# A change to a kernel

A Trainium2 kernel in Tile for eight cores. Each change is traced through the code before it is run; then its result is given, and at the end why.

## The kernel

This version passes the check below.

~~~python
import contextlib
import ml_dtypes
import numpy as np
import concourse.bass as bass
import concourse.tile as tile
from concourse import mybir
BF = mybir.dt.bfloat16
F32 = mybir.dt.float32
AF = mybir.ActivationFunctionType
OP = mybir.AluOpType
AX = mybir.AxisListType.X
P = 128
H = 16
DH = 8
NEG = -30000.0
NK = 154
DUM = (4, 4, 0, 0)
LEAD = 3
LEAD0 = 0
VU = 14
WARM = (2, 1, 0, 9, 2, 1, 3, 0, 1, 4, 1)
SPLIT = (0, 3, 6, 9, 12, 15, 16)
NCH = 20
EXP = 16
def input_shard_spec():
    return {
        "x": ("core_a", None, None),
        "ctx_1024": ("core_a", None, None),
    }
def _tables():
    idx = np.arange(P)
    ident = (idx[:, None] == idx[None, :]).astype(np.float32)
    tok = 8 * (idx % 64 // 4) + 4 * (idx // 64) + idx % 4
    perm = (idx[:, None] == tok[None, :]).astype(np.float32)
    le = (tok[:, None] <= tok[None, :]).astype(np.float32)
    gt = (tok[:, None] > tok[None, :]).astype(np.float32)
    neg = np.where(tok[None, :] < tok[:, None], NEG, 0.0)
    block = (idx[:, None] // DH == (np.arange(256)[None, :] // 16)).astype(np.float32)
    ones = np.ones((P, P), np.float32)
    tail = np.zeros((P, 4), np.float32)
    own = np.zeros((P, NCH, 2), np.float32)
    for c in range(NCH):
        for a in range(2):
            own[:, c, a] = (P * c + idx) // NK == (P * c) // NK + a
    hm = (idx[:, None] // DH == np.arange(H)[None, :]).astype(np.float32)
    had = np.array([[1.0]])
    while had.shape[0] < P:
        had = np.block([[had, had], [had, -had]])
    msel = np.repeat((idx[:, None] % DH == np.arange(DH)[None, :]).astype(np.float32), 16, axis=1)
    per = np.zeros((P, 8, 7), np.float32)
    for core in range(8):
        for j in range(3):
            live = j < core % 4
            per[:, core, j] = 1.0 if live else 0.0
            per[:, core, 4 + j] = 0.0 if live else NEG
    off = np.where((idx[:, None] < DH) & (idx[None, :] % DH != idx[:, None]), NEG, 0.0)
    bf = np.concatenate([ident, le, gt, neg, block, ones, off, msel, ones / P, tail, hm, per.reshape(P, 56), had, own.reshape(P, 2 * NCH), -ident, perm], axis=1).astype(ml_dtypes.bfloat16)
    rowsel = (idx[:, None] % DH == np.arange(DH)[None, :]).astype(np.float32)
    hmask = (idx[:, None] // DH == np.arange(H)[None, :]).astype(np.float32)
    fp = np.concatenate([rowsel, hmask, ident], axis=1).astype(np.float32)
    return bf, fp
def kernel(tc, ins, outs):
    nc = tc.nc
    V, S, G, T, SP = nc.vector, nc.scalar, nc.gpsimd, nc.tensor, nc.sync
    bf_np, fp_np = _tables()
    bfd = nc.inline_tensor(bf_np, name="tab_bf")
    fpd = nc.inline_tensor(fp_np, name="tab_fp")
    out = outs[0]
    with contextlib.ExitStack() as es:
        sb = es.enter_context(tc.sbuf_pool(name="sb", bufs=1))
        wk_ = es.enter_context(tc.sbuf_pool(name="wk", bufs=3))
        pp = es.enter_context(tc.psum_pool(name="pp", bufs=6))
        es.enter_context(nc.allow_low_precision(reason="bf16 products are summed in fp32 or are bf16 by design"))
        es.enter_context(nc.allow_non_contiguous_dma(reason="small strided parameter loads"))
        def bank(dtype=F32):
            return pp.tile([P, 512 if dtype == F32 else 1024], dtype, name="bank", tag="bank")
        with tc.manual_schedule(engines={V.engine, S.engine, T.engine, G.engine}):
            res = _layer(nc, tc, es, ins, (bfd, fpd), sb, wk_, bank)
            NG = 2
            every = [sb.tile([P, 4 * P], BF, name=f"every{g}") for g in range(NG)]
            with tc.collective(replica_groups=[list(range(8))], shared_outs=[t_[:] for t_ in every], sems=NG) as cc:
                for g in range(NG):
                    cc.remote_dma_broadcast_einops(every[g][:], res[64 * g : 64 * g + 64], remote_sem=cc.sems[g], repeat="R (a b) f -> S (R a) (b f)", sizes={"b": 4})
                for g in range(NG):
                    cc.wait_inc(cc.sems[g], 16, acquire=[every[g][:]])
        of = out[:, :, :].rearrange("b s d -> (b s d)").rearrange("(p g f) -> g p f", p=P, g=NG)
        for g in range(NG):
            SP.dma_start(out=of[g], in_=every[g][:])
def _layer(nc, tc, es, ins, tabs, sb, wk_, bank):
        V, S, G, T, SP = nc.vector, nc.scalar, nc.gpsimd, nc.tensor, nc.sync
        bfd, fpd = tabs
        xall = sb.tile([P, 4, P], BF, name="xall")
        xo = sb.tile([P, P], BF, name="xo")
        wall = sb.tile([P, 424], BF, name="wall")
        tb = sb.tile([P, 1356], BF, name="tb")
        idt = sb.tile([P, P], BF, name="idt")
        tf = sb.tile([P, 152], F32, name="tf")
        ident = tb[:, 0:128]
        le = tb[:, 128:256]
        gt = tb[:, 256:384]
        negm = tb[:, 384:512]
        block = tb[:, 512:768]
        ones = tb[:, 768:896]
        off = tb[0:8, 896:1024]
        avg = tb[:, 1152:1280]
        msel = tb[:, 1024:1152]
        hmb = tb[:, 1284:1300]
        rowsel = tf[:, 0:8]
        hmask = tf[:, 8:24]
        identf = tf[:, 24:152]
        xb = ins["x"][0]
        hadm = sb.tile([P, 2 * P + 2 * NCH], BF, name="hadm")
        had = hadm[:, 0:P]
        own = hadm[:, P : P + 2 * NCH]
        nident = hadm[:, P + 2 * NCH :]
        wz = sb.tile([P, 512], BF, name="wz")
        V.memset(wz[:], 0.0)
        S.preload_act_table_set("natural_log_exp_and_others")
        pec = T.partition_id() % 4
        delta = sb.tile([P, H], BF, name="delta")
        lamp = sb.tile([P, P], BF, name="lamp")
        gw2 = sb.tile([8, P], BF, name="gw2")
        SP.dma_start(out=xall[:], in_=xb.rearrange("(c p) d -> p c d", p=P))
        S.dma_start(out=idt[:], in_=bfd[:, 1612 + 2 * NCH : 1740 + 2 * NCH])
        SP.dma_start(out=wall[:, 384:400], in_=ins["L0_attn_Wf"][:, :])
        SP.dma_start(out=wall[:, 400:416], in_=ins["L0_attn_Wbet"][:, :])
        S.dma_start(out=tb[:, 1152:1356], in_=bfd[:, 1152:1356])
        G.dma_start(out=lamp[:], in_=ins["L0_attn_lamb_params"][:].rearrange("(o n) -> o n", o=1).broadcast_to([P, P]))
        G.dma_start(out=delta[:], in_=ins["L0_attn_delta"][:].rearrange("(o n) -> o n", o=1).broadcast_to([P, H]))
        S.dma_start(out=wall[:, 128:256], in_=ins["L0_attn_Wk"][:, :])
        SP.dma_start(out=wall[:, 256:384], in_=ins["L0_attn_Wv"][:, :])
        G.dma_start(out=wall[:, 0:128], in_=ins["L0_attn_Wq"][:, :])
        SP.dma_start(out=tb[:, 0:1152], in_=bfd[:, 0:1152])
        pid = SP.partition_id()
        w1T = [sb.tile([P, 4, 512], BF, name=f"w1T{e}") for e in range(4)]
        w2T = [sb.tile([P, 4, 512], BF, name=f"w2T{e}") for e in range(4)]
        def load_w1(e4):
            SP.dma_start_transpose(out=w1T[e4][:].rearrange("p e f -> p (e f)"), in_=ins["L0_ffn_w1"][4 * e4 : 4 * e4 + 4].rearrange("e f d -> (e f) d"))
        def load_w2(e4):
            SP.dma_start_transpose(out=w2T[e4][:], in_=ins["L0_ffn_w2"][4 * e4 : 4 * e4 + 4].rearrange("e d f -> (e d) f"))
        SP.dma_start(out=tf[:], in_=fpd[:, :])
        SP.dma_start(out=wall[:, 416:424], in_=ins["L0_attn_gate_w1"][:, :])
        SP.dma_start(out=gw2[:], in_=ins["L0_attn_gate_w2"][:, :])
        cx0 = sb.tile([P, P], BF, name="cx0")
        cx1 = sb.tile([26, P], BF, name="cx1")
        SP.dma_start(out=cx0[:], in_=ins["ctx_1024"][0][0:128, :])
        SP.dma_start(out=cx1[:], in_=ins["ctx_1024"][0][128:154, :])
        xw = sb.tile([P, 4, P], BF, name="xw")
        for n_, nm in ((1, "Wk"), (2, "Wv")):
            SP.dma_start(out=xw[:, n_], in_=ins["L0_xattn_" + nm][:, :])
        xbc = sb.tile([P, 3], BF, name="xbc")
        for n_, nm in ((1, "bk"), (2, "bv")):
            G.dma_start(out=xbc[:, n_ : n_ + 1], in_=ins["L0_xattn_" + nm][:].rearrange("(p o) -> p o", o=1))
        xr = xb[bass.ds((pid % 4) * P, P), :].rearrange("(a g b) d -> g a b d", g=2, b=4)
        for g in range(2):
            SP.dma_start(out=xo[64 * g : 64 * g + 64], in_=xr[g])
        for n_, nm in ((0, "Wq"), (3, "Wo")):
            SP.dma_start(out=xw[:, n_], in_=ins["L0_xattn_" + nm][:, :])
        Wo = sb.tile([P, P], BF, name="Wo")
        SP.dma_start(out=Wo[:], in_=ins["L0_attn_Wo"][:, :])
        nw = sb.tile([P, 1], BF, name="nw")
        SP.dma_start(out=nw[:], in_=ins["L0_attn_norm_weight"][:].rearrange("(p o) -> p o", o=1))
        bo = sb.tile([P, P], BF, name="bo")
        SP.dma_start(out=bo[:], in_=ins["L0_xattn_bo"][:].rearrange("(o n) -> o n", o=1).broadcast_to([P, P]))
        bqb = sb.tile([P, P], BF, name="bqb")
        SP.dma_start(out=bqb[:], in_=ins["L0_xattn_bq"][:].rearrange("(o n) -> o n", o=1).broadcast_to([P, P]))
        keys = sb.tile([16, P], BF, name="keys")
        rw = sb.tile([16, P], BF, name="rw")
        rb = sb.tile([16, 1], BF, name="rb")
        SP.dma_start(out=keys[:], in_=ins["L0_ffn_keys"][:, :])
        SP.dma_start(out=rw[:], in_=ins["L0_ffn_rw"][:, :])
        SP.dma_start(out=rb[:], in_=ins["L0_ffn_rb"][:].rearrange("(p o) -> p o", o=1))
        b2 = sb.tile([P, P], BF, name="b2")
        V.memset(b2[:], 0.0)
        SP.dma_start(out=b2[0:16], in_=ins["L0_ffn_b2"][:, :])
        SP.dma_start(out=hadm[:], in_=bfd[:, 1356 : 1612 + 2 * NCH])
        bo_c = sb.tile([P, 1], BF, name="bo_c")
        SP.dma_start(out=bo_c[:], in_=ins["L0_xattn_bo"][:].rearrange("(p o) -> p o", o=1))
        for e4 in range(4):
            load_w1(e4)
        for e4 in range(4):
            load_w2(e4)
        pev = V.partition_id()
        eps6 = sb.tile([P, 1], F32, name="eps6")
        eps5 = sb.tile([P, 1], F32, name="eps5")
        V.memset(eps6[:], 1e-6)
        V.memset(eps5[:], 1e-5)
        mhalf = sb.tile([P, 1], F32, name="mhalf")
        V.memset(mhalf[:], -0.5)
        onesf = sb.tile([16, P], F32, name="onesf")
        V.memset(onesf[:], 1.0)
        vt9 = sb.tile([P, NCH, 2, 9], BF, name="vt9")
        V.memset(vt9[:], 1.0)
        p1 = sb.tile([P, NCH * P], BF, name="p1")
        V.memset(p1[:, H * NK :], 0.0)
        lamd = sb.tile([P, 8, 8, 16], BF, name="lamd")
        V.memset(lamd[:], 0.0)
        sel0 = sb.tile([P, P], BF, name="sel0")
        V.memset(sel0[:], 0.0)
        V.memset(sel0[:, 0:1], 1.0 / P)
        s64 = sb.tile([P, P], BF, name="s64")
        V.memset(s64[:], 1.0 / 64)
        def warm(n, cols=512, after=None):
            wp = bank()
            lhs = wz[:, 0:128] if after is None else after
            for _ in range(n):
                T.matmul(wp[0 : lhs.shape[1], 0:cols], lhsT=lhs, rhs=wz[:, 0:cols], start=True, stop=True)
        warm(3)
        xT = sb.tile([P, 4, P], BF, name="xT")
        per = sb.tile([P, 7], BF, name="per")
        for k, eng in enumerate((V, S)):
            tp0 = bank()
            for c in (2 * k, 2 * k + 1):
                src = xall[:, c - 1] if c else xall[:].rearrange("p c d -> p (c d)")[:, bass.ds(pec * P, P)]
                T.matmul(tp0[:, 128 * (c % 2) : 128 * (c % 2) + 128], lhsT=src, rhs=idt[:], start=(c % 2 == 0), stop=(c % 2 == 1), skip_group_check=True)
            src = tp0[:, 0:256].rearrange("p (c t) -> p c t", c=2)
            if eng is V:
                V.tensor_copy(xT[:, 0:2], src)
                V.tensor_copy(per[:], tb[:, bass.ds(1300 + pev * 7, 7)])
            else:
                xt_tail = src
        warm(1)
        lam = sb.tile([P, P], F32, name="lam")
        lam2 = sb.tile([P, P], F32, name="lam2")
        S.activation(lam[:], lamp[:], AF.Abs)
        S.activation(lam[:], lam[:], AF.Exp, scale=-1.0)
        G.tensor_scalar(out=lam2[:], in0=lamp[:], scalar1=0.0, scalar2=0.25, op0=OP.max, op1=OP.add)
        S.activation(xT[:, 2:4], xt_tail, AF.Copy)
        S.activation(lam[:], lam[:], AF.Ln, bias=1.0)
        G.tensor_tensor(out=lam[:], in0=lam[:], in1=lam2[:], op=OP.add)
        lpd = lamd[:].rearrange("p h i j -> p h (i j)")[:, :, 0:128:17]
        G.tensor_copy(lpd, lam[:, 0:64].rearrange("p (h i) -> p h i", i=8))
        G.tensor_tensor(out=lpd[64:128], in0=lam[64:128, 0:64].rearrange("p (h i) -> p h i", i=8), in1=lpd[64:128], op=OP.subtract)
        kvpool = tc.psum_pool(name="kvp", bufs=1)
        kvc = kvpool.__enter__()
        kb_ = kvc.tile([P, 4, P], F32, name="kb_")
        vb_ = kvc.tile([P, 4, P], F32, name="vb_")
        zb = bank()
        z4 = zb[:, 0:128].rearrange("p (c n) -> p c n", c=4)
        for c in range(4):
            T.matmul(z4[:, c], lhsT=xT[:, c], rhs=wall[:, 384:416], start=(c == 0), stop=False, skip_group_check=True)
        T.matmul(z4[:, :, 0:16], lhsT=avg, rhs=delta[:].rearrange("p (o h) -> p o h", o=1).broadcast_to([P, 4, 16]), start=False, stop=True, skip_group_check=True)
        kTb = bank()
        ssb = bank()
        qb = ssb[:, 256:384]
        T.matmul(kTb[:], lhsT=wall[:, 128:256], rhs=xT[:].rearrange("p c t -> p (c t)"), start=True, stop=True)
        for c in range(4):
            T.matmul(kb_[:, c], lhsT=xT[:, c], rhs=wall[:, 128:256], start=(c == 0), stop=(c == 3), skip_group_check=True)
        for c in range(4):
            T.matmul(vb_[:, c], lhsT=xT[:, c], rhs=wall[:, 256:384], start=(c == 0), stop=(c == 3), skip_group_check=True)
        T.matmul(qb, lhsT=xT[:, 0], rhs=wall[:, 0:128], start=True, stop=True, skip_group_check=True)
        T.matmul(ssb[:, 128:256], lhsT=wall[:, 0:128], rhs=xT[:, 0], start=True, stop=True, skip_group_check=True)
        sqT = sb.tile([P, 5, P], BF, name="sqT")
        def norms(c0, c1):
            for c in range(c0, c1):
                T.matmul(ssb[:, 16 * c : 16 * c + 16], lhsT=sqT[:, c], rhs=hmb, start=True, stop=True, skip_group_check=True)
        az = sb.tile([P, 4, 32], F32, name="az")
        lnk = sb.tile([P, 5, 16], F32, name="lnk")
        kraw = sb.tile([P, 4, P], BF, name="kraw")
        kT3 = kTb[:].rearrange("p (c t) -> p c t", c=4)
        S.activation(az[:], z4, AF.Abs)
        S.activation(az[:], az[:], AF.Exp, scale=-1.0)
        S.activation(sqT[:, 0:2], kT3[:, 0:2], AF.Square)
        S.activation(az[:], az[:], AF.Ln, bias=1.0)
        S.activation(sqT[:, 2:4], kT3[:, 2:4], AF.Square)
        norms(0, 4)
        S.activation(lnk[:, 0:4], ssb[:, 0:64].rearrange("p (c h) -> p c h", c=4), AF.Ln, bias=eps6[:, 0:1])
        S.activation(kraw[:], kb_[:], AF.Copy)
        ls = sb.tile([P, 4, 32], F32, name="ls")
        V.scalar_tensor_tensor(out=ls[:], in0=z4, scalar=0.0, in1=az[:], op0=OP.min, op1=OP.subtract)
        mlf = sb.tile([P, 3, 16], BF, name="mlf")
        V.tensor_tensor(out=mlf[:], in0=ls[:, 1:4, 0:16], in1=per[:, 0:3].rearrange("p (c o) -> p c o", o=1).broadcast_to([P, 3, 16]), op=OP.mult)
        lbm = sb.tile([P, 4, 16], F32, name="lbm")
        G.tensor_tensor(out=lbm[:], in0=ls[:, :, 16:32], in1=per[:, 3:7].rearrange("p (c o) -> p c o", o=1).broadcast_to([P, 4, 16]), op=OP.add)
        L = sb.tile([P, H, P], BF, name="L")
        def lop(eng, h):
            if eng is S:
                S.activation(L[:, h], le, AF.Copy, scale=ls[:, 0, h : h + 1])
            elif eng is V:
                V.tensor_scalar(out=L[:, h], in0=le, scalar1=ls[:, 0, h : h + 1], scalar2=None, op0=OP.mult)
            else:
                G.tensor_scalar(out=L[:, h], in0=le, scalar1=ls[:, 0, h : h + 1], scalar2=1.0, op0=OP.mult, op1=OP.mult)
        X = sb.tile([P, 4, 16, 2], F32, name="X")
        rps = bank()
        for h in (2, 5, 4, 8):
            lop(G, h)
        S.activation(sqT[:, 4], ssb[:, 128:256], AF.Square)
        lop(S, 0)
        for j in range(3):
            o = rps[:, 16 * j : 16 * j + 16]
            T.matmul(o, lhsT=gt, rhs=mlf[:, j], start=(j == 0), stop=(j == 2), skip_group_check=True)
            for jj in range(j + 1, 3):
                T.matmul(o, lhsT=ones, rhs=mlf[:, jj], start=False, stop=(jj == 2), skip_group_check=True)
        dsb = []
        for b in range(4):
            ds_ = bank()
            T.matmul(ds_[:], lhsT=ident, rhs=negm.rearrange("p (o t) -> p o t", o=1).broadcast_to([P, 4, P]), start=True, stop=False)
            dsb.append(ds_)
        norms(4, 5)
        lop(V, 1)
        lop(V, 3)
        V.scalar_tensor_tensor(out=X[:, :, :, 1], in0=lnk[:, 0:4], scalar=-0.5, in1=lbm[:], op0=OP.mult, op1=OP.add)
        lop(V, 6)
        V.tensor_tensor(out=X[:, 1:4, :, 1], in0=X[:, 1:4, :, 1], in1=rps[:, 0:48].rearrange("p (c h) -> p c h", c=3), op=OP.add)
        lop(V, 7)
        V.scalar_tensor_tensor(out=X[:, :, :, 0], in0=lnk[:, 0:4], scalar=-0.5, in1=X[:, :, :, 1], op0=OP.mult, op1=OP.add)
        S.activation(X[:, 1:4], X[:, 1:4], AF.Exp)
        S.activation(X[:, 0], X[:, 0], AF.Exp)
        for h in (9, 10, 11, 12):
            lop(V, h)
        lfrep = sb.tile([P, H, 8], BF, name="lfrep")
        G.tensor_copy(lfrep[:], ls[:, 0, 0:16].rearrange("p (h o) -> p h o", o=1).broadcast_to([P, H, 8]))
        kvs = sb.tile([P, 4, H, 2, 8], BF, name="kvs")
        G.tensor_tensor(
            out=kvs[:, 1:4, :, 0].rearrange("p c h i -> p (c h) i"), in0=kraw[:, 1:4].rearrange("p c (h i) -> p (c h) i", i=8),
            in1=X[:, 1:4, :, 0:1].rearrange("p c h o -> p (c h) o").broadcast_to([P, 48, 8]), op=OP.mult)
        rq = sb.tile([P, 16], F32, name="rq")
        E = sb.tile([P, 8, P], BF, name="E")
        D = sb.tile([P, H, P], BF, name="D")
        V.tensor_tensor(
            out=kvs[:, 1:4, :, 1].rearrange("p c h i -> p (c h) i"), in0=vb_[:, 1:4].rearrange("p c (h i) -> p (c h) i", i=8),
            in1=X[:, 1:4, :, 1:2].rearrange("p c h o -> p (c h) o").broadcast_to([P, 48, 8]), op=OP.mult)
        V.tensor_tensor(out=kvs[:, 0, :, 1], in0=vb_[:, 0].rearrange("p (h i) -> p h i", i=8), in1=X[:, 0, :, 1:2].broadcast_to([P, H, 8]), op=OP.mult)
        V.tensor_tensor(out=kvs[:, 0, :, 0], in0=kraw[:, 0].rearrange("p (h i) -> p h i", i=8), in1=X[:, 0, :, 0:1].broadcast_to([P, H, 8]), op=OP.mult)
        def decay(b):
            T.matmul(dsb[b][:], lhsT=gt, rhs=L[:, 4 * b : 4 * b + 4], start=False, stop=True)
            for _ in range(DUM[b]):
                T.matmul(ssb[:, 128:256], lhsT=wz[:, 0:128], rhs=wz[:, 0:128], start=True, stop=True, skip_group_check=True)
            S.activation(D[:, 4 * b : 4 * b + 4], dsb[b][:].rearrange("p (h t) -> p h t", h=4), AF.Exp)
        decay(0)
        decay(1)
        def carry(k, dst):
            o = dst[:].rearrange("p c t -> p (c t)")
            T.matmul(o, lhsT=off, rhs=ident[0:8, 4 * k : 4 * k + 4].rearrange("p (i o) -> p i o", o=1).broadcast_to([8, 4, P]), start=True, stop=False)
            T.matmul(o, lhsT=lfrep[:].rearrange("p h i -> p (h i)"), rhs=le.rearrange("p (o t) -> p o t", o=1).broadcast_to([P, 4, P]), start=False, stop=True)
            S.activation(E[:, 4 * k : 4 * k + 4], dst[:], AF.Exp)
        lop(G, 13)
        carry(0, kb_)
        decay(2)
        sps = bank()
        for j in range(3):
            T.matmul(sps[:, 0:256], lhsT=kraw[:, j + 1], rhs=kvs[:, j + 1].rearrange("p h a i -> p (h a i)"), start=(j == 0), stop=(j == 2))
        carry(1, vb_)
        hps = [bank(), bank()]
        U = sb.tile([P, H, 8, 16], BF, name="U")
        def uop(eng, h0, h1):
            n = h1 - h0
            eng.tensor_tensor(
                out=U[:, h0:h1], in0=kraw[:, 0, 8 * h0 : 8 * h1].rearrange("p (h i o) -> p h i o", i=8, o=1).broadcast_to([P, n, 8, 16]),
                in1=kvs[:, 0, h0:h1].rearrange("p h a j -> p h (a j)").rearrange("p h (o j) -> p h o j", o=1).broadcast_to([P, n, 8, 16]), op=OP.mult)
        smask = sb.tile([P, 256], BF, name="smask")
        Mm = sb.tile([P, H, 9, 8], F32, name="Mm")
        W = sb.tile([P, H, 8, 9, 8], F32, name="W")
        uop(G, 5, 8)
        uop(G, 8, 12)
        uop(G, 12, VU)
        uop(V, 0, 4)
        V.tensor_tensor(out=smask[:], in0=sps[:, 0:256], in1=block, op=OP.mult)
        uop(V, 4, 5)
        lop(V, 14)
        lop(V, 15)
        uop(V, VU, 16)
        Hb = sb.tile([P, H, 8, 8], F32, name="Hb")
        Hg = sb.tile([P, H, 8, 8], BF, name="Hg")
        def du(b):
            for hh in (1, 2, 3, 0) if b == 1 else range(4):
                h = 4 * b + hh
                T.matmul(hps[b][:, 128 * hh : 128 * hh + 128], lhsT=D[:, h], rhs=U[:, h].rearrange("p i j -> p (i j)"), start=(b > 1 and hh == 0), stop=False, skip_group_check=True)
        def em(b):
            h4 = hps[b][:].rearrange("p (h i j) -> p h i j", h=4, i=8)
            for i in range(8):
                T.matmul(h4[:, :, i], lhsT=E[:, i], rhs=smask[:, 64 * b : 64 * b + 64].rearrange("p (h j) -> p h j", h=4), start=False, stop=True, skip_group_check=True)
            S.activation(Mm[:, 4 * b : 4 * b + 4, 0:8, 0], h4[:, :, :, 0], AF.Copy)
            S.activation(W[:, 4 * b : 4 * b + 4, 1:8, 0:8, 0].rearrange("p h j r -> p h r j"), h4[:, :, :, 1:8], AF.Copy)
        lam3 = lam[:].rearrange("p (h i) -> p h i", i=8)
        def ridge(h0, h1):
            wd = W[:, h0:h1].rearrange("p h j r s -> p h (j r s)")[:, :, 80:576:80]
            G.tensor_tensor(out=wd, in0=wd, in1=lam3[:, h0:h1, 1:8], op=OP.add)
        def lm(b):
            T.matmul(hps[b][:], lhsT=s64[:], rhs=lamd[:, 4 * b : 4 * b + 4].rearrange("p h i j -> p (h i j)"), start=True, stop=False, skip_group_check=True)
        S.activation(Mm[:, :, 8, 0], qb.rearrange("p (h i) -> p h i", i=8)[:, :, 0], AF.Copy)
        S.activation(W[:, :, 1:8, 8, 0], qb.rearrange("p (h i) -> p h i", i=8)[:, :, 1:8], AF.Copy)
        Lp = sb.tile([P, H, 9, 8], F32, name="Lp")
        rd = sb.tile([P, H], F32, name="rd")
        tmp = sb.tile([P, H, 8], F32, name="tmp")
        xs = sb.tile([P, H, 8], BF, name="xs")
        pr = sb.tile([P, H, 8, 8], BF, name="pr")
        og = sb.tile([P, H, 8], F32, name="og")
        o2 = sb.tile([P, H, 8], F32, name="o2")
        om = sb.tile([P, H], F32, name="om")
        ob = sb.tile([P, H, 8], BF, name="ob")
        halves = ((0, 8), (8, 16))
        def solver(h0, h1):
            n_ = h1 - h0
            hs = slice(h0, h1)
            if h0:
                ridge(8, 16)
                yield V.tensor_tensor(out=Mm[:, hs, 0, 0], in0=Mm[:, hs, 0, 0], in1=lam3[:, hs, 0], op=OP.add)
            for j in range(8):
                n = 9 - j
                if j:
                    yield V.tensor_tensor(
                        out=W[:, hs, j, j:9, j], in0=Lp[:, hs, j:9, j - 1], in1=Mm[:, hs, j, j - 1 : j].broadcast_to([P, n_, n]), op=OP.mult)
                    yield V.tensor_reduce(out=Mm[:, hs, j:9, j], in_=W[:, hs, j, j:9, 0 : j + 1], axis=AX, op=OP.add)
                yield V.reciprocal(rd[:, hs], Mm[:, hs, j, j])
                last = V.scalar_tensor_tensor(
                    out=Lp[:, hs, j + 1 : 9, j], in0=Mm[:, hs, j + 1 : 9, j], scalar=-1.0,
                    in1=rd[:, hs].rearrange("p (h o) -> p h o", o=1).broadcast_to([P, n_, 8 - j]), op0=OP.mult, op1=OP.mult)
                if j < 6:
                    q_ = j + 2
                    G.tensor_tensor(
                        out=W[:, hs, q_, q_:9, 1:q_], in0=Lp[:, hs, q_:9, 0 : q_ - 1],
                        in1=Mm[:, hs, q_, 0 : q_ - 1].rearrange("p h (o k) -> p h o k", o=1).broadcast_to([P, n_, 9 - q_, q_ - 1]), op=OP.mult)
                yield last
            for r in range(7, 0, -1):
                yield V.tensor_tensor(out=tmp[:, hs, 0:r], in0=Lp[:, hs, r, 0:r], in1=Lp[:, hs, 8, r : r + 1].broadcast_to([P, n_, r]), op=OP.mult)
                yield V.tensor_tensor(out=Lp[:, hs, 8, 0:r], in0=Lp[:, hs, 8, 0:r], in1=tmp[:, hs, 0:r], op=OP.add)
            yield V.tensor_copy(xs[:, hs], Lp[:, hs, 8, :])
            yield V.tensor_tensor(out=pr[:, hs], in0=Hg[:, hs], in1=xs[:, hs].rearrange("p h (o i) -> p h o i", o=1).broadcast_to([P, n_, 8, 8]), op=OP.mult)
            yield V.tensor_tensor(out=pr[:, hs, :, 0:4], in0=pr[:, hs, :, 0:4], in1=pr[:, hs, :, 4:8], op=OP.add)
            yield V.tensor_tensor(out=pr[:, hs, :, 0:2], in0=pr[:, hs, :, 0:2], in1=pr[:, hs, :, 2:4], op=OP.add)
            yield V.tensor_tensor(out=og[:, hs], in0=pr[:, hs, :, 0], in1=pr[:, hs, :, 1], op=OP.add)
            yield V.tensor_tensor(out=o2[:, hs], in0=og[:, hs], in1=og[:, hs], op=OP.mult)
            yield V.tensor_reduce(out=om[:, hs], in_=o2[:, hs], axis=AX, op=OP.add)
            S.activation(om[:, hs], om[:, hs], AF.Ln, bias=eps5[:, 0:1], scale=1.0 / 8)
            S.activation(om[:, hs], om[:, hs], AF.Exp, scale=-0.5)
            for _ in range(LEAD + 1 if h0 == 0 else 0):
                yield True
            yield V.tensor_tensor(out=ob[:, hs], in0=og[:, hs], in1=om[:, hs].rearrange("p (h o) -> p h o", o=1).broadcast_to([P, n_, 8]), op=OP.mult)
        streams = [solver(*hv) for hv in halves]
        lm(0)
        lm(1)
        du(0)
        du(1)
        em(0)
        em(1)
        decay(3)
        hps += [bank(), bank()]
        du(2)
        em(2)
        for _ in range(LEAD0):
            next(streams[0])
        du(3)
        em(3)
        for b in range(4):
            h4 = hps[b][:].rearrange("p (h i j) -> p h i j", h=4, i=8)
            S.activation(Hb[:, 4 * b : 4 * b + 4].rearrange("p h j i -> p h i j"), h4[:, :, :, 8:16], AF.Copy, scale=-1.0)
        S.activation(lnk[:, 4], ssb[:, 64:80], AF.Ln, bias=eps6[:, 0:1])
        S.activation(rq[:], lnk[:, 4], AF.Exp, scale=-0.5)
        kvpool.__exit__(None, None, None)
        pt = es.enter_context(tc.psum_pool(name="pt", bufs=2))
        gps = bank()
        T.matmul(gps[0:8, 0:128], lhsT=wall[:, 416:424], rhs=xT[:, 0], start=True, stop=True)
        g1 = sb.tile([8, P], BF, name="g1")
        S.activation(g1[:], gps[0:8, 0:128], AF.Copy)
        cps = bank(BF)
        T.transpose(cps[:, 0:128], cx0[:], ident)
        T.transpose(cps[:, 128:154], cx1[:], ident[0:26, 0:26])
        cxT = sb.tile([P, 2, NK], BF, name="cxT")
        S.activation(cxT[:], cps[:, 0:NK].rearrange("p (o k) -> p o k", o=1).broadcast_to([P, 2, NK]), AF.Copy)
        gps2 = bank()
        T.matmul(gps2[:, 0:128], lhsT=g1[:], rhs=gw2[:], start=True, stop=True)
        gz = sb.tile([P, P], F32, name="gz")
        ga = sb.tile([P, P], F32, name="ga")
        S.activation(gz[:], gps2[:, 0:128], AF.Relu, scale=-1.0)
        S.activation(ga[:], gps2[:, 0:128], AF.Abs)
        sc = 1.0 / np.sqrt(8.0)
        bks = sb.tile([P, 1], F32, name="bks")
        G.tensor_scalar(out=bks[:], in0=xbc[:, 1:2], scalar1=float(sc), scalar2=1.0, op0=OP.mult, op1=OP.mult)
        kps = bank()
        T.matmul(kps[:, 0:NK], lhsT=xw[:, 1], rhs=cxT[:, 0], start=True, stop=True)
        kT = sb.tile([P, NK], F32, name="kT")
        S.activation(kT[:], kps[:, 0:NK], AF.Identity, bias=bks[:, 0:1], scale=float(sc))
        S.activation(ga[:], ga[:], AF.Exp, scale=-1.0)
        kbk = sb.tile([P, H, NK], BF, name="kbk")
        vt = sb.tile([P, NCH, 2, 9], BF, name="vt")
        bvb = sb.tile([P, P], BF, name="bvb")
        bob = sb.tile([P, P], BF, name="bob")
        nwf = sb.tile([P, 1], F32, name="nwf")
        Wo2 = sb.tile([P, P], BF, name="Wo2")
        WoT = sb.tile([P, 2, P], BF, name="WoT")
        Woh = sb.tile([P, 2, P], BF, name="Woh")
        Wqh = sb.tile([P, P], BF, name="Wqh")
        w1h = sb.tile([P, EXP, 512], BF, name="w1h")
        k2 = sb.tile([16, P], F32, name="k2")
        ks = sb.tile([16, 1], F32, name="ks")
        hid = sb.tile([16, 16], BF, name="hid")
        cst = sb.tile([16, 1], F32, name="cst")
        cd = sb.tile([16, 16], F32, name="cd")
        constb = sb.tile([P, 16], F32, name="constb")
        wrT = sb.tile([P, 16], F32, name="wrT")
        wrN = sb.tile([P, 2, 16], BF, name="wrN")
        wrF = sb.tile([P, 16], F32, name="wrF")
        wrH = sb.tile([P, 2, 16], BF, name="wrH")
        x1h = sb.tile([P, P], BF, name="x1h")
        y2s = sb.tile([P, 2, P], BF, name="y2s")
        y1h = sb.tile([P, P], BF, name="y1h")
        def kb_mask(eng, h):
            if eng is S:
                S.activation(kbk[:, h], kT[:], AF.Copy, scale=hmask[:, h : h + 1])
            else:
                G.tensor_scalar(out=kbk[:, h], in0=kT[:], scalar1=hmask[:, h : h + 1], scalar2=1.0, op0=OP.mult, op1=OP.mult)
        def heads_of(c):
            return (P * c) // NK, (min(P * (c + 1), H * NK) - 1) // NK + 1
        def values():
            vps = bank()
            cxr = cxT[:].rearrange("p a k -> p (a k)")
            for c in range(NCH):
                h0 = heads_of(c)[0]
                n = min(16, P - 8 * h0)
                T.matmul(vps[:, 16 * c : 16 * c + n], lhsT=cxr[:, (P * c) % NK : (P * c) % NK + P], rhs=xw[:, 2, 8 * h0 : 8 * h0 + n], start=(c == 0), stop=(c == NCH - 1), skip_group_check=True)
            T.matmul(vps[:, 16 * NCH - 8 : 16 * NCH], lhsT=wz[:, 0:128], rhs=wz[:, 0:8], start=False, stop=True, skip_group_check=True)
            S.activation(vt9[:, :, :, 0:8], vps[:, 0 : 16 * NCH].rearrange("p (c a i) -> p c a i", a=2, i=8), AF.Copy)
            S.activation(ga[:], ga[:], AF.Ln, bias=1.0)
        def gate_sum():
            G.tensor_tensor(out=gz[:], in0=gz[:], in1=ga[:], op=OP.add)
        def gate_exp():
            S.activation(gz[:], gz[:], AF.Exp, scale=-1.0)
        def gate_q():
            g3 = gz[:].rearrange("p (h i) -> p h i", i=8)
            G.tensor_tensor(out=g3, in0=g3, in1=rq[:].rearrange("p (h o) -> p h o", o=1).broadcast_to([P, H, 8]), op=OP.mult)
        def gate_fold(h0, h1):
            G.tensor_tensor(out=Hg[:, h0:h1], in0=Hb[:, h0:h1], in1=gz[:].rearrange("p (h i o) -> p h i o", i=8, o=1)[:, h0:h1].broadcast_to([P, h1 - h0, 8, 8]), op=OP.mult)
        def out_weights():
            S.activation(nwf[:], nw[:], AF.Copy)
            S.activation(k2[:], keys[:], AF.Square, accum_out=ks[:])
            S.activation(Wo2[:], Wo[:], AF.Copy, scale=nwf[:, 0:1])
            S.activation(hid[:], ident[0:16, 0:16], AF.Copy, scale=0.5)
            wot = bank(BF)
            T.transpose(wot[:, 0:128], xw[:, 3], ident)
            T.transpose(wot[:, 128:256], Wo2[:], ident)
            S.activation(WoT[:], wot[:, 0:256].rearrange("p (a n) -> p a n", a=2), AF.Copy)
        def out_weights_h():
            woh = bank()
            T.matmul(woh[:, 0:128], lhsT=WoT[:, 0], rhs=had, start=True, stop=False, skip_group_check=True)
            T.matmul(woh[:, 128:256], lhsT=WoT[:, 1], rhs=had, start=False, stop=False, skip_group_check=True)
            T.matmul(woh[:, 256:384], lhsT=had, rhs=xw[:, 0], start=False, stop=True, skip_group_check=True)
            S.activation(Woh[:], woh[:, 0:256].rearrange("p (a n) -> p a n", a=2), AF.Copy)
            S.activation(Wqh[:], woh[:, 256:384], AF.Copy, scale=1.0 / P)
        def up_weights(e):
            t_ = bank()
            T.matmul(t_[:], lhsT=had, rhs=w1T[e // 4][:, e % 4], start=True, stop=True)
            S.activation(w1h[:, e], t_[:], AF.Copy, scale=1.0 / P)
        def spread():
            G.tensor_tensor(out=vt[:], in0=vt9[:], in1=own.rearrange("p (c a u) -> p c a u", a=2, u=1).broadcast_to([P, NCH, 2, 9]), op=OP.mult)
            G.tensor_copy(bvb[:], xbc[:, 2:3].broadcast_to([P, P]))
            G.tensor_copy(bob[:], bo_c[:].broadcast_to([P, P]))
        def router_a():
            G.memset(x1h[:, 0:1], 1.0)
            G.memset(y1h[:, 0:1], 0.0)
            G.memset(y2s[:, :, 0:1], 0.0)
            G.tensor_tensor(out=cst[:], in0=rb[:], in1=ks[:], op=OP.subtract)
            G.tensor_scalar(out=cd[:], in0=identf[0:16, 0:16], scalar1=cst[:, 0:1], scalar2=0.5, op0=OP.mult, op1=OP.mult)
        def router_b(wps):
            T.matmul(wps[:, 0:16], lhsT=keys[:], rhs=ident[0:16, 0:16], start=True, stop=False, skip_group_check=True)
            T.matmul(wps[:, 0:16], lhsT=rw[:], rhs=hid[:], start=False, stop=True, skip_group_check=True)
            T.matmul(wps[:, 16:32], lhsT=onesf[:], rhs=cd[:], start=True, stop=True, skip_group_check=True)
        def router_e(wps):
            S.activation(wrT[:], wps[:, 0:16], AF.Copy)
            S.activation(wrN[:, 0], wrT[:], AF.Copy)
            S.activation(constb[:], wps[:, 16:32], AF.Copy)
            G.tensor_tensor(out=wrN[:, 1], in0=wrT[:], in1=wrN[:, 0], op=OP.subtract)
        def router_c(wps):
            for k in range(2):
                T.matmul(wps[:, 32:48], lhsT=had, rhs=wrN[:, k], start=(k == 0), stop=(k == 1), skip_group_check=True)
        def router_f(wps):
            S.activation(wrF[:], wps[:, 32:48], AF.Copy, scale=1.0 / P)
            S.activation(wrF[0:1], wps[0:1, 32:48], AF.Copy, scale=0.0)
            S.activation(wrH[:, 0], wrF[:], AF.Copy)
            G.tensor_tensor(out=wrH[:, 1], in0=wrF[:], in1=wrH[:, 0], op=OP.subtract)
        masks = [(lambda h=h: kb_mask(G, h)) for h in range(H)]
        work = [values, out_weights, out_weights_h]
        for e in range(EXP):
            work.append(lambda e=e: up_weights(e))
        work.insert(8, gate_sum)
        work.insert(11, gate_exp)
        work += [gate_q, lambda: gate_fold(0, 8), lambda: gate_fold(8, 16), router_a]
        for h in range(4, 7):
            work += [masks[h], (lambda h=h: kb_mask(S, h + 4))]
        work += [masks[h] for h in (7, 11, 12, 13, 14, 15, 0, 1, 2, 3)]
        work.append(spread)
        for _ in range(LEAD - LEAD0):
            next(streams[0])
        ticks = 0
        while streams:
            streams = [g for g in streams if next(g, None) is not None]
            ticks += 1
            if ticks > 3 and work:
                work.pop(0)()
        assert not work
        SP.dma_start(out=w1h[0:1], in_=ins["L0_ffn_b1"][:, :].rearrange("(o e) f -> o e f", o=1))
        def rstd_of(ps, name):
            r_ = sb.tile([P, 1], F32, name=name)
            jk = sb.tile([P, P], BF, name="jk", tag="jk", bufs=2)
            S.activation(jk[:, 1:128], ps[:, 1:128], AF.Square, accum_out=r_[:])
            S.activation(r_[:], r_[:], AF.Ln, bias=eps5[:, 0:1], scale=1.0 / (P * P))
            S.activation(r_[:], r_[:], AF.Exp, scale=-0.5)
            return r_
        def transposed(src, name, n=0):
            t_ = bank(BF)
            T.transpose(t_[:, 0:128], src, ident)
            warm(n)
            d_ = sb.tile([P, P], BF, name=name)
            V.tensor_copy(d_[:], t_[:, 0:128])
            return d_
        y1p = bank()
        y1q = bank()
        T.matmul(y1p[:, 0:128], lhsT=xT[:, 0], rhs=had, start=True, stop=False)
        T.matmul(y1q[:, 0:128], lhsT=xT[:, 0], rhs=had, start=True, stop=False, skip_group_check=True)
        warm(WARM[9], after=xs[:, 0:8].rearrange("p h i -> p (h i)"))
        warm(WARM[3], after=xs[:].rearrange("p h i -> p (h i)"))
        warm(WARM[8], after=ob[:, 0:8].rearrange("p h i -> p (h i)"))
        obT = transposed(ob[:].rearrange("p h i -> p (h i)"), "obT", WARM[10])
        T.matmul(y1p[:, 0:128], lhsT=obT[:], rhs=Woh[:, 1], start=False, stop=True)
        T.matmul(y1q[:, 0:128], lhsT=obT[:], rhs=Woh[:, 1], start=False, stop=True, skip_group_check=True)
        T.matmul(y1q[:, 128:256], lhsT=obT[:], rhs=Wo2[:], start=False, stop=True, skip_group_check=True)
        wps = pt.tile([P, 512], F32, name="wps", tag="wt")
        V.tensor_copy(y1h[:, 1:128], y1q[:, 1:128])
        r1 = sb.tile([P, 1], F32, name="r1")
        sg = sb.tile([P, 1], F32, name="sg")
        jk = sb.tile([P, P], BF, name="jk", tag="jk", bufs=2)
        S.activation(jk[:, 1:128], y1p[:, 1:128], AF.Square, accum_out=r1[:])
        S.activation(r1[:], r1[:], AF.Ln, bias=eps5[:, 0:1], scale=1.0 / (P * P))
        S.activation(sg[:], r1[:], AF.Exp, scale=0.5)
        S.activation(r1[:], r1[:], AF.Exp, scale=-0.5)
        S.activation(x1h[:, 1:128], y1p[:, 1:128], AF.Copy, scale=r1[:, 0:1])
        y1 = sb.tile([P, P], F32, name="y1")
        V.tensor_tensor(out=y1[:], in0=y1q[:, 128:256], in1=xo[:], op=OP.add)
        warm(WARM[0])
        y1T = transposed(y1h[:], "y1T")
        m1 = sb.tile([P, 1], F32, name="m1")
        V.tensor_scalar(out=m1[:], in0=y1q[:, 0:1], scalar1=1.0 / P, scalar2=None, op0=OP.mult)
        dg = sb.tile([P, P], BF, name="dg")
        V.tensor_scalar(out=dg[:], in0=ident, scalar1=sg[:, 0:1], scalar2=None, op0=OP.mult)
        warm(WARM[1])
        qps = bank()
        T.matmul(qps[:, 0:128], lhsT=Wqh[:], rhs=y1T[:], start=True, stop=False)
        T.matmul(qps[:, 0:128], lhsT=bqb[:], rhs=dg[:], start=False, stop=True)
        x1 = sb.tile([P, P], F32, name="x1")
        V.tensor_scalar(out=x1[:], in0=y1[:], scalar1=m1[:, 0:1], scalar2=r1[:, 0:1], op0=OP.subtract, op1=OP.mult)
        x1r = sb.tile([P, P], F32, name="x1r")
        G.tensor_tensor(out=x1r[:], in0=x1[:], in1=bo[:], op=OP.add)
        qT = sb.tile([P, P], BF, name="qT")
        S.activation(qT[:], qps[:, 0:128], AF.Copy)
        router_b(wps)
        router_e(wps)
        warm(WARM[2])
        mx = sb.tile([P, H], BF, name="mx")
        pT = sb.tile([P, NCH, P], BF, name="pT")
        nb = len(SPLIT) - 1
        sbk = []
        def score(b):
            h0, h1 = SPLIT[b], SPLIT[b + 1]
            s_ = bank()
            T.matmul(s_[:, 0 : (h1 - h0) * NK], lhsT=qT[:], rhs=kbk[:, h0:h1], start=True, stop=False, skip_group_check=True)
            sbk.append(s_[:, 0 : (h1 - h0) * NK])
        ops_ = pt.tile([P, 512], F32, name="wt", tag="wt")
        ends_ = [h * NK // P for h in SPLIT[:-1]]
        HE = ends_[4] * P // NK
        ope = ops_
        ends = [h * NK // P for h in SPLIT[:-1]] + [NCH]
        def smax(b):
            V.tensor_reduce(out=mx[:, SPLIT[b] : SPLIT[b + 1]], in_=sbk[b].rearrange("p (h k) -> p h k", k=NK), axis=AX, op=OP.max)
        def sub(b):
            h0, h1 = SPLIT[b], SPLIT[b + 1]
            T.matmul(sbk[b], lhsT=nident, rhs=mx[:, h0:h1].rearrange("p (h o) -> p h o", o=1).broadcast_to([P, h1 - h0, NK]), start=False, stop=True, skip_group_check=True)
            S.activation(p1[:, h0 * NK : h1 * NK], sbk[b], AF.Exp, scale=r1[:, 0:1])
        trp = {}
        def trans(b):
            t_ = bank(BF)
            for k, c in enumerate(range(ends[b], ends[b + 1])):
                T.transpose(t_[:, 128 * k : 128 * k + 128], p1[:, P * c : P * c + P], ident)
            trp[b] = t_
        def evac(b, eng):
            n0, n = ends[b], ends[b + 1] - ends[b]
            src = trp[b][:, 0 : 128 * n].rearrange("p (h t) -> p h t", t=P)
            if eng is S:
                S.activation(pT[:, n0 : n0 + n], src, AF.Copy)
            else:
                V.tensor_copy(pT[:, n0 : n0 + n], src)
        late = []
        def pv(b):
            for c in range(ends[b], ends[b + 1]):
                h0, h1 = heads_of(c)
                for a, b_, dst in ((h0, min(h1, HE), ope), (max(h0, HE), h1, late[0] if late else None)):
                    if a < b_:
                        T.matmul(
                            dst[:, 9 * a : 9 * b_], lhsT=pT[:, c], rhs=vt[:, c, a - h0 : b_ - h0].rearrange("p a i -> p (a i)"),
                            start=(a == 0 and c == 0) or (a == HE and c == HE * NK // P), stop=False, skip_group_check=True)
        for b in range(nb):
            score(b)
            smax(b)
            if b == 2:
                router_c(wps)
            if b == 3:
                sub(0)
        sub(1)
        sub(2)
        trans(0)
        sub(3)
        trans(1)
        sub(4)
        sub(5)
        trans(2)
        evac(0, V)
        evac(1, V)
        trans(3)
        evac(2, V)
        pv(0)
        evac(3, V)
        trans(4)
        evac(4, V)
        pv(1)
        trans(5)
        evac(5, S)
        rs = sb.tile([P, H], F32, name="rs")
        oc = sb.tile([P, H, 8], BF, name="oc")
        def normed(o9, h0, h1):
            V.reciprocal(rs[:, h0:h1], o9[:, h0:h1, 8])
            V.tensor_tensor(out=oc[:, h0:h1], in0=o9[:, h0:h1, 0:8], in1=rs[:, h0:h1].rearrange("p (h o) -> p h o", o=1).broadcast_to([P, h1 - h0, 8]), op=OP.mult)
        router_f(wps)
        late.append(bank())
        opl = late[0]
        bps = bank()
        bph = bank()
        bpv = bps[:, 128:256]
        hpb = [bank() for _ in range(3)]
        epb = [bank() for _ in range(3)]
        def warm2(n, cols=512):
            for _ in range(n):
                T.matmul(hpb[2][:, 0:cols], lhsT=wz[:, 0:128], rhs=wz[:, 0:cols], start=True, stop=True, skip_group_check=True)
        pv(2)
        pv(3)
        T.matmul(bps[:, 0:128], lhsT=bvb[:], rhs=xw[:, 3], start=True, stop=False, skip_group_check=True)
        for k, o in enumerate((bph[:, 0:128], bpv)):
            T.matmul(o, lhsT=bvb[:], rhs=Woh[:, 0], start=(k == 0), stop=False, skip_group_check=True)
            T.matmul(o, lhsT=bob[:], rhs=had, start=False, stop=False, skip_group_check=True)
            T.matmul(o, lhsT=ident, rhs=x1h[:], start=False, stop=False, skip_group_check=True)
        normed(ope[:, 0:144].rearrange("p (h i) -> p h i", i=9), 0, HE)
        pv(4)
        pv(5)
        warm2(WARM[4])
        o9l = opl[:, 0:144].rearrange("p (h i) -> p h i", i=9)
        normed(o9l, HE, H)
        ocT = transposed(oc[:].rearrange("p h i -> p (h i)"), "ocT")
        warm2(WARM[5])
        T.matmul(bph[:, 0:128], lhsT=ocT[:], rhs=Woh[:, 0], start=False, stop=True, skip_group_check=True)
        T.matmul(bpv, lhsT=ocT[:], rhs=Woh[:, 0], start=False, stop=True, skip_group_check=True)
        T.matmul(bps[:, 0:128], lhsT=ocT[:], rhs=xw[:, 3], start=False, stop=True, skip_group_check=True)
        warm2(WARM[6])
        r2 = rstd_of(bph, "r2")
        V.tensor_copy(y2s[:, 0, 1:128], bpv[:, 1:128])
        y2 = sb.tile([P, P], F32, name="y2")
        V.tensor_tensor(out=y2[:], in0=bps[:, 0:128], in1=x1r[:], op=OP.add)
        V.tensor_tensor(out=y2s[:, 1, 1:128], in0=bpv[:, 1:128], in1=y2s[:, 0, 1:128], op=OP.subtract)
        dg2 = sb.tile([P, P], BF, name="dg2")
        V.tensor_scalar(out=dg2[:], in0=ident, scalar1=r2[:, 0:1], scalar2=None, op0=OP.mult)
        S.preload_act_table(AF.Gelu)
        tfp = pt.tile([P, 512], F32, name="wtf", tag="wt")
        hpb.append(pt.tile([P, 512], F32, name="wt", tag="wt"))
        tbf = tfp[:, 256:512].bitcast(BF)
        x2T = sb.tile([P, P], BF, name="x2T")
        ybf = epb[1][:, 256:384].bitcast(BF)
        hTs = {}
        def gelu(e):
            hTs[e] = wk_.tile([P, 4, P], BF, name="hT", bufs=5)
            for k in ((0, 2), (2, 4)) if e == 0 else ((0, 4),):
                S.activation(hTs[e][:, k[0] : k[1]], hpb[e % 4][:].rearrange("p (k t) -> p k t", k=4)[:, k[0] : k[1]], AF.Gelu)
        def ffn1(e, act=True):
            hp = hpb[e % 4]
            for ft in range(4):
                T.matmul(hp[:, 128 * ft : 128 * ft + 128], lhsT=w1h[:, e, 128 * ft : 128 * ft + 128], rhs=x2T[:], start=(ft == 0), stop=(ft == 3), skip_group_check=True)
            if act:
                gelu(e)
        def ep_of(e):
            return epb[e % 3][:, 0:128]
        def ffn2(e):
            for ft in range(4):
                T.matmul(ep_of(e), lhsT=hTs[e][:, ft], rhs=w2T[e // 4][:, ft, 128 * (e % 4) : 128 * (e % 4) + 128], start=(ft == 0), stop=(ft == 3), skip_group_check=True)
        gb = sb.tile([P, P], BF, name="gb")
        G.memset(gb[:], 0.0)
        gm = sb.tile([P, 16], F32, name="gm")
        acc = [sb.tile([P, P], F32, name=f"acc{k}") for k in range(2)]
        def accum(e):
            a = acc[e % 2]
            if e < 2:
                V.tensor_scalar(out=a[:], in0=ep_of(e), scalar1=gm[:, e : e + 1], scalar2=None, op0=OP.mult)
            else:
                V.scalar_tensor_tensor(out=a[:], in0=ep_of(e), scalar=gm[:, e : e + 1], in1=a[:], op0=OP.mult, op1=OP.add)
            if e == 4:
                V.scalar_tensor_tensor(out=a[:], in0=x2[:], scalar=den[:, 0:1], in1=a[:], op0=OP.mult, op1=OP.add)
            if e == 15:
                V.tensor_tensor(out=acc[0][:], in0=acc[0][:], in1=acc[1][:], op=OP.add)
        for k in range(2):
            T.transpose(ybf[:, 128 * k : 128 * k + 128], y2s[:, k], ident)
        y2T = sb.tile([P, 2, P], BF, name="y2T")
        V.tensor_copy(y2T[:], ybf[:, 0:256].rearrange("p (a t) -> p a t", a=2))
        xtp = tfp[:, 384:512]
        T.matmul(xtp, lhsT=sel0[:], rhs=ones, start=True, stop=False, skip_group_check=True)
        warm2(WARM[7])
        T.matmul(xtp, lhsT=y2s[:, 0], rhs=dg2[:], start=False, stop=True, skip_group_check=True)
        V.tensor_copy(x2T[:], xtp)
        lps = epb[2][:, 0:16]
        T.matmul(lps, lhsT=y2T[:, 0], rhs=wrH[:, 0], start=True, stop=False, skip_group_check=True)
        T.matmul(lps, lhsT=y2T[:, 0], rhs=wrH[:, 1], start=False, stop=False, skip_group_check=True)
        T.matmul(lps, lhsT=y2T[:, 1], rhs=wrH[:, 0], start=False, stop=True, skip_group_check=True)
        ffn1(0, False)
        lg = sb.tile([P, 16], F32, name="lg")
        V.scalar_tensor_tensor(out=lg[:], in0=lps, scalar=r2[:, 0:1], in1=constb[:], op0=OP.mult, op1=OP.add)
        t8 = sb.tile([P, 8], F32, name="t8")
        V.max(out=t8[:], in_=lg[:])
        th = sb.tile([P, 16], F32, name="th")
        S.activation(th[:], lg[:], AF.Tanh, bias=t8[:, 0:1], scale=-1.0)
        gelu(0)
        ffn1(1)
        m2 = sb.tile([P, 1], F32, name="m2")
        V.tensor_scalar(out=m2[:], in0=bpv[:, 0:1], scalar1=-1.0, scalar2=1.0 / P, op0=OP.add, op1=OP.mult)
        x2 = sb.tile([P, P], F32, name="x2")
        V.tensor_scalar(out=x2[:], in0=y2[:], scalar1=m2[:, 0:1], scalar2=r2[:, 0:1], op0=OP.subtract, op1=OP.mult)
        V.tensor_scalar(out=th[:], in0=th[:], scalar1=1.0, scalar2=None, op0=OP.add)
        mask = sb.tile([P, 16], F32, name="mask")
        V.tensor_scalar(out=mask[:], in0=lg[:], scalar1=t8[:, 3:4], scalar2=None, op0=OP.is_ge)
        V.reciprocal(th[:], th[:])
        den = sb.tile([P, 1], F32, name="den")
        V.scalar_tensor_tensor(out=gm[:], in0=th[:], scalar=0.5, in1=mask[:], op0=OP.subtract, op1=OP.mult, accum_out=den[:])
        ffn1(2)
        G.tensor_copy(gb[:, 0:16], gm[:])
        epd = sb.tile([P, 1], F32, name="epd")
        V.tensor_scalar(out=epd[:], in0=den[:], scalar1=den[:, 0:1], scalar2=1e-5, op0=OP.mult, op1=OP.mult)
        gT = sb.tile([P, P], BF, name="gT")
        for e in range(3, EXP + 3):
            if e < EXP:
                ffn1(e)
            if e == 7:
                T.transpose(tbf[:, 128:256], gb[:], ident)
                V.tensor_copy(gT[:], tbf[:, 128:256])
            if e == 9:
                T.matmul(tfp[:, 0:128], lhsT=gT[:], rhs=b2[:], start=True, stop=True, skip_group_check=True)
                V.tensor_tensor(out=acc[1][:], in0=tfp[:, 0:128], in1=acc[1][:], op=OP.add)
            ffn2(e - 3)
            accum(e - 3)
        S.preload_act_table_set("natural_log_exp_and_others")
        res = sb.tile([P, P], BF, name="res")
        st = sb.tile([P, 6], F32, name="st")
        mv = sb.tile([P, 2], F32, name="mv")
        V.bn_stats(out=st[:], in_=acc[0][:])
        V.bn_aggr(out=mv[:], in_=st[:])
        S.activation(mv[:, 1:2], mv[:, 1:2], AF.Ln, bias=epd[:, 0:1])
        S.activation(mv[:, 1:2], mv[:, 1:2], AF.Exp, scale=-0.5)
        V.tensor_scalar(out=res[:], in0=acc[0][:], scalar1=mv[:, 0:1], scalar2=mv[:, 1:2], op0=OP.subtract, op1=OP.mult)
        return res
~~~

## The check

Each version is built for the chip and then run in the instruction-level simulator with its race detector on. The run must end, and the outputs must be finite and agree with the reference within bounds. A version can fail by a data race, a semaphore race, a deadlock, NaN or inf, wrong values, a read of memory that it has not written, or a refusal by the build. The simulator fills memory that was never written with NaN and refuses most reads of bytes that still belong to an earlier tile. Tile gives a tile its slot at its first write; tiles of one tag take their slots in the order in which the code first writes them, while other ready work may be reordered; a deadlock over slots is found when the kernel is built.

## Change 1, to the kernel above

~~~diff
--- before.py
+++ after.py
@@ -14,7 +14,7 @@
 DH = 8
 NEG = -30000.0
 NK = 154
-DUM = (4, 4, 0, 0)
+DUM = (0, 0, 0, 0)
 LEAD = 3
 LEAD0 = 0
 VU = 14
@@ -292,11 +292,16 @@
             for jj in range(j + 1, 3):
                 T.matmul(o, lhsT=ones, rhs=mlf[:, jj], start=False, stop=(jj == 2), skip_group_check=True)
         dsb = []
-        for b in range(4):
+        def dmask():
             ds_ = bank()
             T.matmul(ds_[:], lhsT=ident, rhs=negm.rearrange("p (o t) -> p o t", o=1).broadcast_to([P, 4, P]), start=True, stop=False)
             dsb.append(ds_)
+        for _ in range(3):
+            dmask()
         norms(4, 5)
+        kb2 = bank()
+        for k, o in enumerate((kb_[:].rearrange("p c t -> p (c t)"), kb2[:])):
+            T.matmul(o, lhsT=off, rhs=ident[0:8, 4 * k : 4 * k + 4].rearrange("p (i o) -> p i o", o=1).broadcast_to([8, 4, P]), start=True, stop=False)
         lop(V, 1)
         lop(V, 3)
         V.scalar_tensor_tensor(out=X[:, :, :, 1], in0=lnk[:, 0:4], scalar=-0.5, in1=lbm[:], op0=OP.mult, op1=OP.add)
@@ -330,18 +335,18 @@
         decay(0)
         decay(1)
         def carry(k, dst):
-            o = dst[:].rearrange("p c t -> p (c t)")
-            T.matmul(o, lhsT=off, rhs=ident[0:8, 4 * k : 4 * k + 4].rearrange("p (i o) -> p i o", o=1).broadcast_to([8, 4, P]), start=True, stop=False)
+            o = dst[:].rearrange("p c t -> p (c t)") if k == 0 else dst[:]
             T.matmul(o, lhsT=lfrep[:].rearrange("p h i -> p (h i)"), rhs=le.rearrange("p (o t) -> p o t", o=1).broadcast_to([P, 4, P]), start=False, stop=True)
-            S.activation(E[:, 4 * k : 4 * k + 4], dst[:], AF.Exp)
+            S.activation(E[:, 4 * k : 4 * k + 4].rearrange("p i t -> p (i t)"), o, AF.Exp)
         lop(G, 13)
         carry(0, kb_)
+        carry(1, kb2)
         decay(2)
-        sps = bank()
+        sps = rps[:, 256:512]
         for j in range(3):
-            T.matmul(sps[:, 0:256], lhsT=kraw[:, j + 1], rhs=kvs[:, j + 1].rearrange("p h a i -> p (h a i)"), start=(j == 0), stop=(j == 2))
-        carry(1, vb_)
+            T.matmul(sps, lhsT=kraw[:, j + 1], rhs=kvs[:, j + 1].rearrange("p h a i -> p (h a i)"), start=(j == 0), stop=(j == 2), skip_group_check=True)
         hps = [bank(), bank()]
+        dmask()
         U = sb.tile([P, H, 8, 16], BF, name="U")
         def uop(eng, h0, h1):
             n = h1 - h0
@@ -355,7 +360,7 @@
         uop(G, 8, 12)
         uop(G, 12, VU)
         uop(V, 0, 4)
-        V.tensor_tensor(out=smask[:], in0=sps[:, 0:256], in1=block, op=OP.mult)
+        V.tensor_tensor(out=smask[:], in0=sps, in1=block, op=OP.mult)
         uop(V, 4, 5)
         lop(V, 14)
         lop(V, 15)
@@ -366,12 +371,13 @@
             for hh in (1, 2, 3, 0) if b == 1 else range(4):
                 h = 4 * b + hh
                 T.matmul(hps[b][:, 128 * hh : 128 * hh + 128], lhsT=D[:, h], rhs=U[:, h].rearrange("p i j -> p (i j)"), start=(b > 1 and hh == 0), stop=False, skip_group_check=True)
-        def em(b):
+        def em(b, eng=S):
             h4 = hps[b][:].rearrange("p (h i j) -> p h i j", h=4, i=8)
             for i in range(8):
                 T.matmul(h4[:, :, i], lhsT=E[:, i], rhs=smask[:, 64 * b : 64 * b + 64].rearrange("p (h j) -> p h j", h=4), start=False, stop=True, skip_group_check=True)
-            S.activation(Mm[:, 4 * b : 4 * b + 4, 0:8, 0], h4[:, :, :, 0], AF.Copy)
-            S.activation(W[:, 4 * b : 4 * b + 4, 1:8, 0:8, 0].rearrange("p h j r -> p h r j"), h4[:, :, :, 1:8], AF.Copy)
+            cp = (lambda o, x: V.tensor_copy(o, x)) if eng is V else (lambda o, x: S.activation(o, x, AF.Copy))
+            cp(Mm[:, 4 * b : 4 * b + 4, 0:8, 0], h4[:, :, :, 0])
+            cp(W[:, 4 * b : 4 * b + 4, 1:8, 0:8, 0].rearrange("p h j r -> p h r j"), h4[:, :, :, 1:8])
         lam3 = lam[:].rearrange("p (h i) -> p h i", i=8)
         def ridge(h0, h1):
             wd = W[:, h0:h1].rearrange("p h j r s -> p h (j r s)")[:, :, 80:576:80]
@@ -431,9 +437,9 @@
         lm(0)
         lm(1)
         du(0)
+        em(0)
         du(1)
-        em(0)
-        em(1)
+        em(1, V)
         decay(3)
         hps += [bank(), bank()]
         du(2)
~~~

### Trace

1. Hunks in order.
 (a) `DUM` becomes all zeros, so the filler matmuls into `ssb[:, 128:256]` vanish.
 (b) The four-trip mask loop becomes `dmask()`, called three times. A tile `kb2` of tag "bank" is added, and the `off` matmuls for both carries are issued early into `kb_` and `kb2`.
 (c) `carry` loses its `off` matmul. Carry 1 uses `kb2` instead of `vb_` and moves before `decay(2)`. `sps` becomes `rps[:, 256:512]`, and the fourth `dmask()` follows `hps = [bank(), bank()]`.
 (d) `smask` reads `sps` directly.
 (e) `em` gains an engine argument with a lambda `cp`.
 (f) `em(0)` moves before `du(1)`, and `em(1, V)` copies on the Vector engine.

2. `DUM`. With zeros, `for _ in range(DUM[b])` runs no trips. The removed matmuls wrote zeros over `ssb[:, 128:256]` after `S.activation(sqT[:, 4], ssb[:, 128:256], AF.Square)`, its last reader. Their `start=True` also cleared bits in that bank, but later reads touch only columns 64:80 and `qb` at 256:384, and no later matmul accumulates there. Nothing depended on the fillers.

3. Slots of tag "bank", six in all. Around the masks the first writes run: `zb`, `kTb`, `ssb`, `rps`, `dsb0`, `dsb1`, `dsb2`, `kb2`, then `dsb3`, `hps0`, `hps1`, `hps2`, `hps3`. `hps` is called before the fourth `dmask()`, yet the mask matmul is issued before `lm(0)`, so `dsb3` is first.
 At `kb2`: `ssb`, `rps`, three masks and `kb2` make six. This needs `zb` and `kTb` released. Their last readers are `ls` on Vector and `sqT[:, 2:4]` on Scalar, both ahead of any wait on these later PE writes. The old code also held six here, with `dsb3` in place of `kb2`.

4. Can `dsb3` get a slot? `ssb` stays until `lnk[:, 4]`, and `rps` now stays until `smask`. That leaves `dsb0`, `dsb1`, `dsb2` and `kb2` to give up slots. `dsb0` is released by the exp in `decay(0)`, which needs L heads 0 to 3 (Scalar 0, Vector 1 and 3, GpSimd 2) and a PE matmul issued earlier. None waits on `dsb3`.
 `hps0` then takes `dsb1`'s slot, or another freed one; `hps1` takes `dsb2`'s or `kb2`'s. Their exps come from `decay(1)`, `carry(1)` and `decay(2)`, all before `lm(0)` in program order. At `du(2)` the holders are `ssb`, `hps0`, `hps1` and perhaps `dsb3`, with `rps` gone because `em(0)` already needed `smask`; `hps2` and `hps3` fit. For `gps`, `dsb3` has been read by `decay(3)`. No cycle over slots appears.

5. Early `off` write to `kb_`. Who still reads `kb_`? Only `S.activation(kraw[:], kb_[:], AF.Copy)`. It stands earlier in program order, so the new matmul carries a write-after-read dependency on it. Is there a loop in queue order? PE reaches the `off` matmul after `norms(4, 5)`, which needs `sqT[:, 4]` from Scalar; Scalar issues that after `kraw`, and `kraw` follows the Ln over `norms(0, 4)`, earlier on PE. All edges point backwards.

6. Accumulation in the carries. For k=0: `off` with `start=True, stop=False`, then `lfrep` with `start=False` into `kb_`. Between them PE writes `dsb` banks, which are other banks, so the set bits survive and the second matmul adds. For k=1 the same holds in `kb2`, whose slot is its own until the exp. Shapes: `kb_[:]` flattened is [128, 512] and `kb2[:]` is [128, 512]; `off` is [8, 128] and the rhs is [8, 4, 128], starting at `ident` columns 0 and 4. The exp writes `E[:, 4 * k : 4 * k + 4]` flattened to 512. The sums match the old ones, E rows 0:4 and 4:8. `lfrep` is written by GpSimd before `carry(0)` in program order.

7. `sps` inside `rps`. Columns 0:48 hold the decay sums; 256:512 is 1 KiB of the same 2 KiB bank. The first `sps` matmul has `start=True`: PSUM in the Trainium skill says this clears the bits of the whole bank but not data, so the question is whether anyone still accumulates into or reads 0:48. The three j groups end at their last trip. The reader is `V.tensor_tensor(out=X[:, 1:4, :, 1], ..., in1=rps[:, 0:48]...)`. `sps` needs `kvs[:, 1:4]`, which needs `X` after the Exp, which needs that add. So a PE write against the Vector read in one bank cannot overlap. Trips j=0, 1, 2 accumulate 256 columns with `skip_group_check=True`; `smask` reads after j=2. One PSUM operand on Vector, `block` in SBUF: legal.

8. `vb_` is no longer written after its projection; its readers are the two `kvs` products on Vector. `kvpool.__exit__` then frees both banks as before, after the `carry(0)` exp has read `kb_`.

9. `em(0)` before `du(1)`. `hps0`: `lm(0)` starts the bank, `du(0)` adds four heads, `em(0)` adds eight i slices. Needs: E rows 0 to 7 (both carries are already issued), `smask`, and `D` of `decay(0)`. `smask` on Vector follows `uop(V, 0, 4)` and waits only on earlier PE work. `du(1)` then needs U heads 4 (Vector) and 5 to 7 (GpSimd), neither waiting on `em(0)`. `hps1` is a different bank, so its accumulation is not disturbed.

10. `em(1, V)`. Source `h4[:, :, :, 0]` is [128, 4, 8] fp32 PSUM, destination `Mm[:, 4:8, 0:8, 0]` the same; the second copy is [128, 4, 8, 7] to the permuted `W` slice, three free dims, within what other Vector lines use. PSUM to SBUF on Vector is legal. It is queued after `uop(V, VU, 16)` and `lop(V, 15)` and before any solver line, so PE's `decay(3)` does not sit behind it: L 14 and 15 come earlier on Vector.

11. Is there a bank conflict on `hps1`? Scalar later reads `h4[:, :, :, 8:16]` of b=1 for `Hb`, while Vector may still be copying. The Trainium skill's PSUM page says even two reads by different engines on one bank collide. Tile serialises same-bank pairs of two engines within a tensor, reads included, so the `Hb` read waits for the Vector copies. Those wait only on `em(1)`, so there is no cycle. Scalar's and Vector's writes to `Mm` and `W` cover disjoint heads or row 8, and the solver reads them through tracked dependencies.

12. Initialisation: `Mm[:, 4:8, 0:8, 0]` and `W[:, 4:8, 1:8, 0:8, 0]` are covered by the Vector copies, the rest by Scalar as before. `dsb[3]` exists when `decay(3)` runs, since the fourth `dmask()` appends it.

13. Weighing. No fault was found. The riskiest new access is `sps` sharing the `rps` bank, closed by the chain from the `in1=rps[:, 0:48]` add through `X` and `kvs` to the first `sps` matmul; next is the longer hold on six slots, closed by the exp in `decay(0)`. The forecast is that the version passes.

Verdict before the run: it passes the check (chance of passing: 90 in 100).

### Result

The version passed the check.

## Why change 1 passed

A near version deadlocked:

~~~text
concourse.bass_interp.DeadlockException: Deadlock detected!
Tile bank_302 (needed by I-304, InstMatmult from kernel.py::302) is waiting for a slot of tag 'bank' (without tag= or offset=, a tile's tag is its name) of pool 'pp' (bufs=6); all of that tag's slots are held by bank_245, bank_280, bank_293, bank_295, bank_297, bank_299.
If the tiles on a line above must be live at the same time, raise bufs= for their tag or give some of them another tag.
Core 0, ins I-328, InstMatmult from kernel.py::329 deadlocked waiting for instruction I-304, InstMatmult from kernel.py::302 to start in instruction I-328
[cut]
~~~

From that version to this one:

~~~diff
--- before.py
+++ after.py
@@ -293,8 +293,10 @@
                 T.matmul(o, lhsT=ones, rhs=mlf[:, jj], start=False, stop=(jj == 2), skip_group_check=True)
         dsb = []
-        for b in range(4):
+        def dmask():
             ds_ = bank()
             T.matmul(ds_[:], lhsT=ident, rhs=negm.rearrange("p (o t) -> p o t", o=1).broadcast_to([P, 4, P]), start=True, stop=False)
             dsb.append(ds_)
+        for _ in range(3):
+            dmask()
         norms(4, 5)
         kb2 = bank()
@@ -345,4 +347,5 @@
             T.matmul(sps, lhsT=kraw[:, j + 1], rhs=kvs[:, j + 1].rearrange("p h a i -> p (h a i)"), start=(j == 0), stop=(j == 2), skip_group_check=True)
         hps = [bank(), bank()]
+        dmask()
         U = sb.tile([P, H, 8, 16], BF, name="U")
         def uop(eng, h0, h1):
~~~

The tightest place is tag "bank", which has `bufs=6`. When `kb2` is first written, `ssb`, `rps` and the mask tiles are all held. `ssb` lasts until `lnk[:, 4]`, and `rps` lasts until `smask`, because `sps = rps[:, 256:512]`. A mask tile is freed only by the `Exp` in `decay`, whose matmul comes later on the Tensor queue than the `off` matmuls.

The near version wrote four masks first, so `kb2` was a seventh live tile. Its message lists six holders, which match the six tiles then live: `ssb`, `rps` and the four masks. It shows `bank_302` unable to get a slot for I-304, with I-328 waiting for I-304 to start. Counted from the hunk headers, line 302 of that version is the `off` matmul, whose new tile is `kb2`, and line 329 is the matmul of `decay`: the wait for a slot sat in front of the work that would have freed one.

In the passing version `for _ in range(3):` makes the total exactly six at `kb2`. The fourth `dmask()` stands after `decay(0)`, `decay(1)`, both carries and `decay(2)`, so the exps of the three decays and of carry 1 can free slots for it and then for the two `hps` tiles; carry 0 reads `kb_`, which is in another pool.

The rule comes from the code and the message: on an engine whose order `tc.manual_schedule` fixes, as it does here, a first write must not need a slot whose release depends on a later instruction of the same queue.

The trace in hindsight. The forecast was right. Steps 3 and 4 decided it: six tiles held at `kb2`, and the slot for the fourth mask released by the exp in `decay(0)`, with no wait on that mask. Recounted, both hold; the near version's six listed holders agree with a limit of exactly six. Step 13 put the `sps` bank first and the six slots second, while the near run shows the slots to be the place that breaks. The pass settles, in the simulator, the doubts over the shared `rps` bank, the early write to `kb_` and the Vector copies in `em(1, V)`; timing on a chip was not run.

To carry over. When a change adds a tile to a full tag or lengthens the life of one, count the live tiles at each first write, and, where `tc.manual_schedule` fixes the order, check that no release needed there depends on work queued behind that write on its own engine.
